# A change to a kernel

A Trainium2 kernel in raw Bass. Each change is traced through the code before it is run; then its result is given, and at the end why.

## The inputs

From the reference program:

~~~python
kernel_name = 'mk_flamingo_gated_d1_seqx_r8_3654a6'
~~~

The reference program's inputs, by name, type and shape:

~~~text
x: float32 [8, 128, 256]
ctx_2048: float32 [8, 128, 256]
g_xattn: float32 [1]
g_ffn: float32 [1]
L0_xattn_w: float32 [256]
L0_xattn_u: float32 [256]
L0_ffn_SU_ug: float32 [256]
L0_ffn_SU_dp: float32 [1024]
L0_ffn_Wscale_ug: float32 [2048]
L0_ffn_Wscale_dp: float32 [256]
L0_ffn_W_up: float32 [1024, 256]
L0_ffn_W_gate: float32 [1024, 256]
L0_ffn_W_down: float32 [256, 1024]
~~~

## The kernel

This version passes the check below. Parts that the changes do not touch are left out, as marked.

~~~python
from contextlib import ExitStack
import concourse.bass as bass
from concourse import mybir
F32 = mybir.dt.float32
F32R = mybir.dt.float32r
ALU = mybir.AluOpType
ACT = mybir.ActivationFunctionType
P = 128
NB = 8
C = 256
INTER = 1024
CT = C // P
JT = INTER // P
GB = 2
NG = NB // GB
GT = GB * P
PAD = P + 1
SLOTS = NG * JT
EPS = 1e-5
C_MAX, C_MIN = 56.0, -50.0
M_NEG, M_POS = 0.45, 0.05
SCALE_UG = C ** -0.5
SCALE_DP = INTER ** -0.5
V_W, V_U, V_SUG, V_SDP, V_SUP, V_SGATE, V_SOUT = 0, 2, 4, 6, 14, 22, 30
NV = 32
# ... lines 26 to 51 stand in the diff
            return stack.enter_context(nc.sbuf_tensor(name, shape, dt))
        def bank(name):
            return stack.enter_context(nc.psum_tensor(name, [P, 512], F32))
        def sem(name):
            return stack.enter_context(nc.semaphore(name))
        X = sb("X", [P, NB, C])
        V = sb("V", [P, NB, C])
        VR = sb("VR", [NV, P])
        VT = sb("VT", [P, NV])
        GATE = sb("GATE", [P, 2])
        TG = sb("TG", [P, 2])
        HI = sb("HI", [P, 2 * P])
        HP = sb("HP", [P, P], F32R)
        HN = sb("HN", [P, P], F32R)
        NI = sb("NI", [P, P], F32R)
        STEP = sb("STEP", [P, CT, GT])
        STEPR = sb("STEPR", [P, CT, GT], F32R)
# ... lines 69 to 74 stand in the diff
        MPOS = sb("MPOS", [P, CT])
        NEGM = sb("NEGM", [P, CT])
# ... lines 77 to 84 stand in the diff
        DN = sb("DN", [P, CT, JT, P])
        DB = sb("DB", [P, CT, JT, P])
        DTH = sb("DTH", [P, JT, C], F32R)
        DTL = sb("DTL", [P, JT, C], F32R)
        MH = sb("MH", [P, JT, C], F32R)
        ML = sb("ML", [P, JT, C], F32R)
        BS1, BS2 = (sb(n, [P, GB, 6]) for n in ("BS1", "BS2"))
        MV1, MV2 = (sb(n, [P, GB, 2]) for n in ("MV1", "MV2"))
        VE1, VE2, RS1, RS2 = (sb(n, [P, GB]) for n in ("VE1", "VE2", "RS1", "RS2"))
        XHAT = sb("XHAT", [P, GB, C])
        Z = sb("Z", [P, GB, C])
        EA = sb("EA", [P, NG, CT, GB, PAD])
        EV = sb("EV", [P, NG, CT, GB, PAD])
        SQ = sb("SQ", [P, CT, GB, PAD])
        SP_ = sb("SP_", [P, CT, GB, PAD])
        NUM, DEN, LND, R0, ERR, Y0, Y = (sb(n, [P, CT, GB, P]) for n in ("NUM", "DEN", "LND", "R0", "ERR", "Y0", "Y"))
        ZH = sb("ZH", [P, CT, GT], F32R)
        ZL = sb("ZL", [P, CT, GT], F32R)
        FH = sb("FH", [P, 2, CT, GT], F32R)
        FL = sb("FL", [P, 2, CT, GT], F32R)
        S = sb("S", [P, RING, GT])
        H = sb("H", [P, RING, GT])
        HH = sb("HH", [P, JT, GT], F32R)
        HL = sb("HL", [P, JT, GT], F32R)
        UG = [bank(f"UG{i}") for i in range(NBANKS)]
        OD = bank("OD")
        KZ = bank("KZ")
        VX = bank("VX")
        YB = bank("YB")
        IDENT = HI[:, P:2 * P]
        x_in = [sem(f"x{i}_in") for i in range(3)]
        ctx_in = [sem(f"ctx{i}_in") for i in range(3)]
# ... lines 117 to 129 stand in the diff
            "scanned", "mixed", "ln_ready", "r0_ready", "err_ready", "y0_ready", "y_ready", "y_turned"))
        x1_ready, stats2, mv2, ve2, rstd2, z_ready, z_turned, z_hi, z_lo, f_full, f_hi, f_lo = (sem(n) for n in (
            "x1_ready", "stats2", "mv2", "ve2", "rstd2", "z_ready", "z_turned", "z_hi", "z_lo", "f_full", "f_hi", "f_lo"))
        silu_ready, h_ready, h_hi, h_lo, down_full, out_ready = (sem(n) for n in (
            "silu_ready", "h_ready", "h_hi", "h_lo", "down_full", "out_ready"))
        x_v = x.rearrange("b p c -> p b c")
        ctx_v = ctx.rearrange("b p c -> p b c")
# ... lines 137 to 175 stand in the diff
        @block.sync
        def _(sp):
            def load_x(i):
                b = slice(GB * i, GB * (i + 1) if i < 2 else NB)
                sp.dma_start(X[:, b, :], x_v[:, b, :]).then_inc(x_in[i], 16)
            def load_ctx(i):
                b = slice(GB * i, GB * (i + 1) if i < 2 else NB)
                sp.dma_start(V[:, b, :], ctx_v[:, b, :]).then_inc(ctx_in[i], 16)
            load_x(0)
            sp.dma_start(VR[:, :], vecs).then_inc(vec_in, 16)
            sp.dma_start(HI[:, :], consts).then_inc(const_in, 16)
            sp.wait_ge(step_clear, 1)
            for r in (0, 32):
                sp.dma_start(STEP[r:r + CT, :, :].rearrange("p t n -> p (t n)"), steps).then_inc(step_in, 16)
            load_ctx(0)
            sp.dma_start(GATE[:, :], gates).then_inc(gate_in, 16)
            for h in range(2):
# ... lines 193 to 195 left out
                for m, w in enumerate((w_gate, w_up)):
                    j = slice(h * JT // 2, (h + 1) * JT // 2)
                    sp.dma_start(WN[:, m, j, :], w.rearrange("(t p) c -> p t c", p=P)[:, j, :]).then_inc(w_in[m, h], 16)
            for t in range(CT):
                sp.dma_start(DN[:, t, :, :], w_down.rearrange("(t p) (j q) -> p t j q", p=P, q=P)[:, t, :, :]).then_inc(wd_in[t], 16)
            load_x(2)
            load_ctx(2)
            for g in range(NG):
                sp.wait_ge(out_ready, g + 1)
                sp.dma_start(out_v[:, GB * g:GB * (g + 1), :], X[:, GB * g:GB * (g + 1), :]).then_inc(stored, 16)
            sp.wait_ge(stored, 16 * NG)
        @block.gpsimd
# ... lines 208 to 254 stand in the diff
                i.then_inc(a_ready, 1)
            def reciprocal(g):
                act.wait_ge(mixed, 2 * g + 1)
                act.activation(LND[:, :, :, :], DEN[:, :, :, :], ACT.Ln).then_inc(ln_ready, 1)
# ... lines 259 to 339 stand in the diff
                    i = dve.tensor_scalar(dst[:, b, :], X[:, GB * g + b, :], MV[:, b, 0:1], RS[:, b:b + 1], ALU.subtract, ALU.mult)
                i.then_inc(ready, 1)
            def stage(name, g):
                if name == "stats1":
# ... lines 344 to 382 stand in the diff
                                             scalar=2.0, in1=Y0[:, :, :, :].rearrange("p t b q -> p (t b q)"), op0=ALU.subtract,
                                             op1=ALU.mult).then_inc(y_ready, 1)
                elif name == "residual":
                    dve.wait_ge(y_turned, g + 1)
                    xg = X[:, GB * g:GB * (g + 1), :]
# ... lines 388 to 398 stand in the diff
                    i.then_inc(z_lo, 1)
                elif name == "fwht":
                    dve.wait_ge(f_hi, g + 1)
# ... lines 402 to 469 stand in the diff
                    dve.wait_ge(alpha, 2)
                if q >= RING:
# ... lines 472 to 490 stand in the diff
                            pe.matmul(KZ[:, t * GT + b * P:t * GT + (b + 1) * P], XHAT[:, b, t * P:(t + 1) * P], IDENT, is_transpose=True,
                                      start=(t == 0 and b == 0), stop=False, skip_group_check=True)
                    if g == 0:
                        pe.wait_ge(wplus, 3)
                        pe.wait_ge(steps_r, 1)
# ... lines 496 to 506 stand in the diff
                    i.then_inc(v_turned, 1)
                elif name == "y":
                    pe.wait_ge(y_ready, g + 1)
                    for b in range(GB):
                        for t in range(CT):
# ... lines 512 to 531 stand in the diff
            def prep(item):
# ... lines 533 to 538 stand in the diff
                    return
# ... lines 540 to 545 stand in the diff
                        src = WN[:, m, j0 + i, t * P:(t + 1) * P] if kind == "w" else DB[:, t, 2 * n + i, :]
                        a = pe.transpose(fill(item)[:, o:o + P], src, IDENT) if item not in LO_ON_ACT else pe.matmul(
                            fill(item)[:, o:o + P], src, IDENT, is_transpose=True, start=(o == 0), stop=False, skip_group_check=True)
# ... lines 549 to 581 stand in the diff
                    for t in range(CT):
                        for w, f in ((WTH, FH), (WTH, FL), (WTL, FH)):
                            a = pe.matmul(fill(("up", q))[:, m * GT:(m + 1) * GT], w[:, m, j, t, :], f[:, g % 2, t, :], start=(n == 0), stop=(n == 5))
                            n += 1
                a.then_inc(bank_full, 1)
            def down(q):
                g, j = divmod(q, JT)
# ... lines 589 to 611 stand in the diff
                down(q)
def hadamard(n):
    import numpy as np
# ... lines 615 to 618 left out
def kernel(**inputs):
# ... lines 620 to 622 left out
    flat = ("L0_xattn_w", "L0_xattn_u", "L0_ffn_SU_ug", "L0_ffn_SU_dp", "L0_ffn_Wscale_ug", "L0_ffn_Wscale_dp")
    arrays = {
        "x": np.ascontiguousarray(inputs["x"]),
        "ctx": np.ascontiguousarray(inputs["ctx_2048"]),
        "vecs": np.concatenate([np.asarray(inputs[n]) for n in flat]).reshape(NV, P),
        "gates": np.ascontiguousarray(np.broadcast_to(np.concatenate([np.asarray(inputs["g_xattn"]), np.asarray(inputs["g_ffn"])]), (P, 2))),
        "consts": np.ascontiguousarray(np.concatenate([hadamard(P), np.eye(P, dtype=np.float32)], axis=1)),
        "steps": np.kron(np.eye(CT, dtype=np.float32), np.tile(np.arange(P, dtype=np.float32), GB)),
# ... lines 631 to 640 left out
~~~

## The check

Each version is built for the chip and then run in the instruction-level simulator with its race detector on. The run must end, and the outputs must be finite and agree with the reference within bounds. A version can fail by a data race, a semaphore race, a deadlock, NaN or inf, wrong values, a read of memory that it has not written, or a refusal by the build. The simulator fills memory that was never written with NaN and refuses most reads of bytes that still belong to an earlier tile.

## Change 1, to the kernel above

~~~diff
--- before.py
+++ after.py
@@ -26,26 +26,48 @@
 NBANKS = 4
 LAG = 5
 RING = 4
-W_FILLS = [("w", n) for n in range(2 * JT // 2)]
-SLOT_FILLS = {1: [("d", 0), ("d", 1)], 2: [("d", 2), ("d", 3)], 3: [("m", 0), ("m", 1)], 4: [("m", 2), ("m", 3)]}
-ORDER = list(W_FILLS)
-for q in range(SLOTS):
-    ORDER += [("up", q)] + SLOT_FILLS.get(q, [])
+PE_STAGES = {
+    -1: [("keys", 0), ("values", 0), ("w", 0), ("w", 1), ("w_rest", 1), ("w", 2), ("w", 3), ("w_rest", 3), ("y", 0), ("keys", 1), ("w", 4), ("w", 5),
+         ("w_rest", 5), ("turn", 0), ("fwht", 0), ("w", 6), ("w", 7), ("w_rest", 7)],
+    0: [("values", 1)],
+    2: [("d", 0), ("d", 1)], 3: [("keys", 2), ("values", 2), ("d", 2), ("d", 3)], 4: [("y", 1), ("m", 0), ("m", 1)], 5: [("m", 2), ("m", 3)],
+    6: [("turn", 1)], 7: [("fwht", 1)],
+    10: [("keys", 3), ("values", 3)], 11: [("y", 2)], 14: [("turn", 2)], 15: [("fwht", 2)],
+    18: [("y", 3)], 20: [("turn", 3)], 22: [("fwht", 3)]}
+ACT_STAGES = {
+    -1: [("setup", 0), ("keys", 0), ("log_table", 0), ("w_hi", 0), ("recip", 0), ("w_hi", 1), ("w_lo", 1), ("w_hi", 2), ("w_hi", 3), ("w_lo", 3),
+         ("keys", 1), ("silu_table", 0), ("w_hi", 4), ("w_hi", 5), ("w_lo", 5), ("turn", 0), ("fwht", 0), ("w_hi", 6)],
+    0: [("w_hi", 7), ("w_lo", 7)], 1: [("scale", 1)],
+    2: [("d_hi", 0), ("d_hi", 1)], 3: [("exp_block", (1, 2)), ("d_hi", 2), ("d_hi", 3)], 4: [("m_hi", 0), ("m_hi", 1)], 5: [("m_hi", 2), ("m_hi", 3)],
+    6: [("turn", 1)], 7: [("fwht", 1)],
+    10: [("exp_block", (2, 3))], 14: [("turn", 2)], 15: [("fwht", 2)],
+    17: [("exp_block", (3, None))], 20: [("turn", 3)], 22: [("fwht", 3)]}
+DVE_STAGES = {
+    -1: [("stats1", 0), ("norm1", 0), ("setup", 0), ("scan_a", 0), ("mix_den", 0), ("av", 0), ("scan_av", 0), ("mix_num", 0), ("quotient", 0),
+         ("w_lo", 0), ("residual", 0), ("norm2", 0), ("stats1", 1), ("norm1", 1), ("w_lo", 2), ("turn", 0), ("w_lo", 4), ("fwht", 0), ("w_lo", 6)],
+    0: [("av", 1)], 1: [("fly", 0), ("fly", 1)], 2: [("fly", 2), ("scan_a", 1), ("mix_den", 1), ("d_lo", 0), ("d_lo", 1)],
+    3: [("scan_av", 1), ("mix_num", 1), ("stats1", 2), ("norm1", 2), ("d_lo", 2), ("d_lo", 3)], 4: [("quotient", 1), ("m_lo", 0), ("m_lo", 1)],
+    5: [("residual", 1), ("m_lo", 2), ("m_lo", 3), ("norm2", 1)], 6: [("turn", 1)], 7: [("av", 2), ("fwht", 1)],
+    8: [("scan_a", 2), ("mix_den", 2)], 9: [("stats1", 3), ("norm1", 3)], 10: [("scan_av", 2), ("mix_num", 2)], 11: [("quotient", 2)],
+    12: [("residual", 2)], 13: [("norm2", 2)], 14: [("av", 3), ("turn", 2)], 15: [("fwht", 2), ("scan_a", 3), ("mix_den", 3)],
+    16: [("scan_av", 3), ("mix_num", 3)], 18: [("quotient", 3)], 19: [("residual", 3), ("norm2", 3)], 20: [("turn", 3)], 22: [("fwht", 3)]}
+POOL_STAGES = {
+    -1: [("rstd1", 0), ("setup", 0), ("error", 0), ("rstd2", 0), ("scale", 0), ("fly", 0), ("rstd1", 1), ("fly", 1), ("fly", 2)],
+    2: [("rstd1", 2)], 3: [("error", 1)], 4: [("rstd2", 1)], 9: [("rstd1", 3)], 10: [("error", 2)], 11: [("rstd2", 2)],
+    17: [("error", 3)], 18: [("rstd2", 3)]}
+def stages(table):
+    return [item for q in range(-1, SLOTS) for item in table.get(q, [])]
+ORDER = []
+for q in range(-1, SLOTS):
+    if q >= 0:
+        ORDER.append(("up", q))
+    ORDER += [item for item in PE_STAGES.get(q, []) if item[0] in ("w", "d", "m")]
 INDEX = {item: n for n, item in enumerate(ORDER)}
-LO_ON_ACT = {("w", n) for n in (1, 3, 5, 7)}
-PE_SLOTS = {1: [("keys", 2)], 4: [("y", 1)], 6: [("turn", 1)], 7: [("fwht", 1)],
-            9: [("keys", 3)], 11: [("y", 2)], 13: [("turn", 2)], 14: [("fwht", 2)],
-            17: [("y", 3)], 19: [("turn", 3)], 20: [("fwht", 3)]}
-ACT_SLOTS = {2: [("exp_block", (1, 2))], 6: [("turn", 1)], 7: [("fwht", 1)],
-             9: [("exp_block", (2, 3))], 13: [("turn", 2)], 14: [("fwht", 2)],
-             15: [("exp_block", (3, None))], 19: [("turn", 3)], 20: [("fwht", 3)]}
-DVE_SLOTS = {0: [("stats1", 2), ("scan", 1)], 1: [("norm1", 2)], 2: [("av", 2)], 3: [("quotient", 1)], 4: [("residual", 1)],
-             5: [("norm2", 1)], 6: [("turn", 1)], 7: [("fwht", 1), ("stats1", 3)],
-             8: [("scan", 2), ("norm1", 3)], 9: [("av", 3)], 10: [("quotient", 2)], 11: [("residual", 2)],
-             12: [("norm2", 2)], 13: [("turn", 2), ("scan", 3)], 14: [("fwht", 2)],
-             16: [("quotient", 3)], 17: [("residual", 3)], 18: [("norm2", 3)], 19: [("turn", 3)], 20: [("fwht", 3)]}
-POOL_SLOTS = {0: [("rstd1", 2)], 3: [("quotient", 1)], 4: [("rstd2", 1)], 7: [("rstd1", 3)],
-              10: [("quotient", 2)], 11: [("rstd2", 2)], 16: [("quotient", 3)], 17: [("rstd2", 3)]}
+KZ_FILLS = [item for item in stages(PE_STAGES) if item[0] in ("keys", "turn")]
+VX_FILLS = [item for item in stages(PE_STAGES) if item[0] in ("values", "fwht")]
+HI_ON_ACT = [(name[0], n) for name, n in stages(ACT_STAGES) if name.endswith("_hi")]
+LO_ON_ACT = [(name[0], n) for name, n in stages(ACT_STAGES) if name.endswith("_lo")]
+LO_ON_DVE = [(name[0], n) for name, n in stages(DVE_STAGES) if name.endswith("_lo")]
 def build(nc, x, ctx, vecs, gates, consts, steps, w_up, w_gate, w_down, out):
     with ExitStack() as stack:
         def sb(name, shape, dt=F32):
@@ -69,6 +91,7 @@
         NEGW = sb("NEGW", [CT, P])
         WPLUS = sb("WPLUS", [P, P], F32R)
         DEC = sb("DEC", [P, CT])
+        NHALF = sb("NHALF", [P, GB])
         SUMU = sb("SUMU", [P, CT])
         CUR = sb("CUR", [P, CT])
         RATIO = sb("RATIO", [P, CT])
@@ -77,8 +100,6 @@
         D = sb("D", [P, CT, GB, PAD])
         ALPHA = sb("ALPHA", [P, JT])
         OUTS = sb("OUTS", [P, CT])
-        NHALF = sb("NHALF", [P, GB])
-        EPST = sb("EPST", [P, GB])
         WN = sb("WN", [P, 2, JT, C])
         WTH = sb("WTH", [P, 2, JT, CT, P], F32R)
         WTL = sb("WTL", [P, 2, JT, CT, P], F32R)
@@ -117,13 +138,14 @@
         const_in, vec_in, step_in, gate_in, stored = (sem(n) for n in ("const_in", "vec_in", "step_in", "gate_in", "stored"))
         w_in = {(m, h): sem(f"w{m}{h}_in") for m in range(2) for h in range(2)}
         wd_in = [sem(f"wd{t}_in") for t in range(CT)]
-        step_clear, plus_clear, pads, halves, d_clear = (sem(n) for n in ("step_clear", "plus_clear", "pads", "halves", "d_clear"))
+        step_clear, plus_clear, pads, d_clear, half = (sem(n) for n in ("step_clear", "plus_clear", "pads", "d_clear", "half"))
         vecs_turned, vecs_kept, tanh_gate, decay_ready, c_ready, m_ready, ratio_ready, decay_set = (sem(n) for n in (
             "vecs_turned", "vecs_kept", "tanh_gate", "decay_ready", "c_ready", "m_ready", "ratio_ready", "decay_set"))
         consts_r, wplus, steps_r, alpha, outs = (sem(n) for n in ("consts_r", "wplus", "steps_r", "alpha", "outs"))
         bank_full, rest_full = sem("bank_full"), sem("rest_full")
         bank_hi, lo_on_act, bank_read = sem("bank_hi"), sem("lo_on_act"), sem("bank_read")
-        wd_scaled, fly_pool, fly_dve = sem("wd_scaled"), sem("fly_pool"), sem("fly_dve")
+        wd_scaled = [sem(f"wd{t}_scaled") for t in range(CT)]
+        fly_pool, fly_dve = sem("fly_pool"), sem("fly_dve")
         stats1, mv1, ve1, rstd1, xhat, k_turned, v_turned, a_ready, av_ready = (sem(n) for n in (
             "stats1", "mv1", "ve1", "rstd1", "xhat", "k_turned", "v_turned", "a_ready", "av_ready"))
         scanned, mixed, ln_ready, r0_ready, err_ready, y0_ready, y_ready, y_turned = (sem(n) for n in (
@@ -137,39 +159,36 @@
         out_v = out.rearrange("b p c -> p b c")
         def fill(item):
             return UG[INDEX[item] % NBANKS]
-        def n_act_lo(upto):
-            return sum(i in LO_ON_ACT for i in ORDER[:upto])
-        def n_dve_read(upto):
-            return sum(i[0] != "up" and i not in LO_ON_ACT for i in ORDER[:upto])
+        def wait_lo(eng, item):
+            if item in LO_ON_ACT:
+                eng.wait_ge(lo_on_act, LO_ON_ACT.index(item) + 1)
+            else:
+                eng.wait_ge(bank_read, LO_ON_DVE.index(item) + 1)
         def wait_bank_free(eng, item):
-            n = INDEX[item] - NBANKS + 1
-            if n > 0:
-                last = ORDER[n - 1]
-                if last in LO_ON_ACT:
-                    eng.wait_ge(lo_on_act, n_act_lo(n))
-                elif last[0] == "up":
+            n = INDEX[item] - NBANKS
+            if n >= 0:
+                last = ORDER[n]
+                if last[0] == "up":
                     eng.wait_ge(h_ready, last[1] + 1)
                 else:
-                    eng.wait_ge(bank_read, n_dve_read(n))
+                    wait_lo(eng, last)
         def n_hi(item):
-            return sum(i[0] != "up" for i in ORDER[:INDEX[item] + 1])
+            return HI_ON_ACT.index(item) + 1
         def parts(item):
             kind, n = item
             if kind == "w":
                 m, j = n % 2, 2 * (n // 2)
                 return [t[:, m, j:j + 2, :, :].rearrange("p j t q -> p (j t q)") for t in (WTH, WTL)]
             return [t[:, 2 * n:2 * n + 2, :].rearrange("p j c -> p (j c)") for t in ((DTH, DTL) if kind == "d" else (MH, ML))]
-        def butterflies(eng, t, done):
-            def stage(step):
-                src, dst = (DN, DB) if step % 2 == 0 else (DB, DN)
-                s, d = (a[:, t, :, :].rearrange("p (n two h) q -> p n two (h q)", two=2, h=1 << step) for a in (src, dst))
-                if step == 0:
-                    eng.wait_ge(wd_scaled, t + 1)
-                else:
-                    eng.wait_ge(done, 2 * step)
-                eng.tensor_tensor(d[:, :, 0, :], s[:, :, 0, :], s[:, :, 1, :], ALU.add).then_inc(done, 1)
-                eng.tensor_tensor(d[:, :, 1, :], s[:, :, 0, :], s[:, :, 1, :], ALU.subtract).then_inc(done, 1)
-            return stage
+        def fly(eng, t, done, step):
+            src, dst = (DN, DB) if step % 2 == 0 else (DB, DN)
+            s, d = (a[:, t, :, :].rearrange("p (n two h) q -> p n two (h q)", two=2, h=1 << step) for a in (src, dst))
+            if step == 0:
+                eng.wait_ge(wd_scaled[t], 1)
+            else:
+                eng.wait_ge(done, 2 * step)
+            eng.tensor_tensor(d[:, :, 0, :], s[:, :, 0, :], s[:, :, 1, :], ALU.add).then_inc(done, 1)
+            eng.tensor_tensor(d[:, :, 1, :], s[:, :, 0, :], s[:, :, 1, :], ALU.subtract).then_inc(done, 1)
         def arrival(g):
             return min(g, 2)
         block = stack.enter_context(nc.Block())
@@ -208,47 +227,48 @@
         def _(pool):
             pool.memset(STEP[:, :, :], 0.0).then_inc(step_clear, 1)
             pool.memset(WPLUS[:, :].bitcast(F32), 0.0).then_inc(plus_clear, 1)
-            pool.memset(NHALF[:, :], -0.5).then_inc(halves, 1)
-            pool.memset(EPST[:, :], EPS).then_inc(halves, 1)
+            pool.memset(NHALF[:, :], -0.5).then_inc(half, 1)
             pool.memset(D[:, :, :, :], 0.0).then_inc(d_clear, 1)
             pool.memset(EA[:, :, :, :, 0:1], 0.0).then_inc(pads, 1)
             pool.memset(EV[:, :, :, :, 0:1], 0.0).then_inc(pads, 1)
             def stage(name, g):
-                if name in ("rstd1", "rstd2"):
-                    mv, MV, ve, VE, rs, RS = (mv1, MV1, ve1, VE1, rstd1, RS1) if name == "rstd1" else (mv2, MV2, ve2, VE2, rstd2, RS2)
-                    pool.wait_ge(mv, g + 1)
-                    pool.tensor_tensor(VE[:, :], MV[:, :, 1], EPST[:, :], ALU.add).then_inc(ve, 1)
+                if name == "setup":
+                    pool.wait_ge(d_clear, 1)
+                    pool.wait_ge(decay_ready, 2)
+                    for t in range(CT):
+                        pool.tensor_scalar(D[:, t, :, 1:PAD], D[:, t, :, 1:PAD], 1.0, DEC[:, t:t + 1], ALU.mult, ALU.add).then_inc(decay_set, 1)
+                    pool.wait_ge(tanh_gate, 2)
+                    pool.tensor_scalar(OUTS[:, :], VT[:, V_SOUT:V_SOUT + CT], TG[:, 1:2], 1.0, ALU.mult, ALU.mult).then_inc(outs, 1)
+                    pool.tensor_scalar(ALPHA[:, :], VT[:, V_SUP:V_SUP + JT], SCALE_DP, 1.0, ALU.mult, ALU.mult).then_inc(alpha, 1)
+                    pool.wait_ge(alpha, 1)
+                    pool.tensor_tensor(ALPHA[:, :], ALPHA[:, :], VT[:, V_SDP:V_SDP + JT], ALU.mult).then_inc(alpha, 1)
+                elif name in ("rstd1", "rstd2"):
+                    ve, VE, rstd, RS = (ve1, VE1, rstd1, RS1) if name == "rstd1" else (ve2, VE2, rstd2, RS2)
+                    pool.wait_ge(half, 1)
                     pool.wait_ge(ve, g + 1)
-                    pool.tensor_tensor(RS[:, :], VE[:, :], NHALF[:, :], ALU.pow).then_inc(rs, 1)
-                else:
+                    pool.tensor_tensor(RS[:, :], VE[:, :], NHALF[:, :], ALU.pow).then_inc(rstd, 1)
+                elif name == "error":
                     pool.wait_ge(r0_ready, g + 1)
-                    pool.tensor_tensor(Y0[:, :, :, :], NUM[:, :, :, :], R0[:, :, :, :], ALU.mult).then_inc(y0_ready, 1)
-            pool.wait_ge(halves, 2)
-            stage("rstd1", 0)
-            pool.wait_ge(d_clear, 1)
-            pool.wait_ge(decay_ready, 2)
-            for t in range(CT):
-                pool.tensor_scalar(D[:, t, :, 1:PAD], D[:, t, :, 1:PAD], 1.0, DEC[:, t:t + 1], ALU.mult, ALU.add).then_inc(decay_set, 1)
-            pool.wait_ge(tanh_gate, 2)
-            pool.tensor_scalar(OUTS[:, :], VT[:, V_SOUT:V_SOUT + CT], TG[:, 1:2], 1.0, ALU.mult, ALU.mult).then_inc(outs, 1)
-            pool.tensor_scalar(ALPHA[:, :], VT[:, V_SUP:V_SUP + JT], SCALE_DP, 1.0, ALU.mult, ALU.mult).then_inc(alpha, 1)
-            pool.wait_ge(alpha, 1)
-            pool.tensor_tensor(ALPHA[:, :], ALPHA[:, :], VT[:, V_SDP:V_SDP + JT], ALU.mult).then_inc(alpha, 1)
-            stage("rstd1", 1)
-            fly = butterflies(pool, 0, fly_pool)
-            fly(0)
-            stage("rstd2", 0)
-            fly(1)
-            fly(2)
-            for q in range(SLOTS):
-                pool.wait_ge(h_hi, q + 1)
-                pool.tensor_tensor(HL[:, q % JT, :], H[:, q % RING, :], HH[:, q % JT, :].bitcast(F32), ALU.subtract).then_inc(h_lo, 1)
-                for name, g in POOL_SLOTS.get(q, []):
+                    pool.tensor_tensor(ERR[:, :, :, :], DEN[:, :, :, :], R0[:, :, :, :], ALU.mult).then_inc(err_ready, 1)
+                elif name == "scale":
+                    pool.wait_ge(outs, 1)
+                    pool.wait_ge(wd_in[g], 16)
+                    pool.tensor_scalar(DN[:, g, :, :], DN[:, g, :, :], OUTS[:, g:g + 1], 1.0, ALU.mult, ALU.mult).then_inc(wd_scaled[g], 1)
+                elif name == "fly":
+                    fly(pool, 0, fly_pool, g)
+            for q in range(-1, SLOTS):
+                if q >= 0:
+                    pool.wait_ge(h_hi, q + 1)
+                    pool.tensor_tensor(HL[:, q % JT, :], H[:, q % RING, :], HH[:, q % JT, :].bitcast(F32), ALU.subtract).then_inc(h_lo, 1)
+                for name, g in POOL_STAGES.get(q, []):
                     stage(name, g)
         @block.scalar
         def _(act):
             def keys(g):
                 act.wait_ge(k_turned, g + 1)
+                if g == 0:
+                    act.wait_ge(m_ready, 2)
+                    act.wait_ge(pads, 1)
                 for t in range(CT):
                     i = act.activation(EA[:, g, t, :, 1:PAD], KZ[:, t * GT:(t + 1) * GT].rearrange("p (b q) -> p b q", b=GB),
                                        ACT.Exp, bias=NEGM[:, t:t + 1])
@@ -259,81 +279,78 @@
                 act.wait_ge(ln_ready, g + 1)
                 act.activation(R0[:, :, :, :], LND[:, :, :, :], ACT.Exp, scale=-1.0).then_inc(r0_ready, 1)
             def stage(name, g):
-                if name == "exp_block":
+                if name == "setup":
+                    act.preload_act_table_set("exp_and_others")
+                    act.wait_ge(const_in, 16)
+                    act.activation(HP[:, :], HI[:, 0:P], ACT.Copy).then_inc(consts_r, 1)
+                    act.activation(HN[:, :], HI[:, 0:P], ACT.Copy, scale=-1.0).then_inc(consts_r, 1)
+                    act.activation(NI[:, :], IDENT, ACT.Copy, scale=-1.0).then_inc(consts_r, 1)
+                    act.wait_ge(decay_ready, 1)
+                    act.activation(DEC[:, :], DEC[:, :], ACT.Exp).then_inc(decay_ready, 1)
+                    act.wait_ge(gate_in, 16)
+                    act.activation(TG[:, 0:1], GATE[:, 0:1], ACT.Tanh, scale=-1.0).then_inc(tanh_gate, 1)
+                    act.activation(TG[:, 1:2], GATE[:, 1:2], ACT.Tanh).then_inc(tanh_gate, 1)
+                    act.wait_ge(c_ready, 3)
+                    act.activation(RATIO[:, :], CUR[:, :], ACT.Exp).then_inc(ratio_ready, 1)
+                elif name == "keys":
+                    keys(g)
+                elif name == "recip":
+                    reciprocal(g)
+                elif name == "log_table":
+                    act.preload_act_table_set("natural_log_exp_and_others")
+                elif name == "silu_table":
+                    act.preload_act_table_set("silu_and_others")
+                elif name == "exp_block":
                     act.preload_act_table_set("natural_log_exp_and_others")
                     reciprocal(g[0])
                     if g[1] is not None:
                         keys(g[1])
                     act.preload_act_table_set("silu_and_others")
+                elif name == "scale":
+                    act.wait_ge(outs, 1)
+                    act.wait_ge(wd_in[g], 16)
+                    act.activation(DN[:, g, :, :], DN[:, g, :, :], ACT.Copy, scale=OUTS[:, g:g + 1]).then_inc(wd_scaled[g], 1)
+                elif name.endswith("_hi"):
+                    item = (name[0], g)
+                    act.wait_ge(bank_full, INDEX[item] + 1)
+                    act.activation(parts(item)[0], fill(item)[:, :], ACT.Copy).then_inc(bank_hi, 1)
+                elif name.endswith("_lo"):
+                    item = (name[0], g)
+                    act.wait_ge(rest_full, LO_ON_ACT.index(item) + 1)
+                    act.activation(parts(item)[1], fill(item)[:, :], ACT.Copy).then_inc(lo_on_act, 1)
                 elif name == "turn":
                     act.wait_ge(z_turned, g + 1)
                     for t in range(CT):
-                        i = act.activation(ZH[:, t, :], KZ[:, t * GT:(t + 1) * GT], ACT.Copy, scale=VT[:, V_SUG + t:V_SUG + t + 1])
-                    i.then_inc(z_hi, 1)
+                        act.activation(ZH[:, t, :], KZ[:, t * GT:(t + 1) * GT], ACT.Copy, scale=VT[:, V_SUG + t:V_SUG + t + 1]).then_inc(z_hi, 1)
                 elif name == "fwht":
                     act.wait_ge(f_full, g + 1)
                     act.activation(FH[:, g % 2, :, :], VX[:, :].rearrange("p (t n) -> p t n", t=CT), ACT.Copy, scale=SCALE_UG).then_inc(f_hi, 1)
-            def prep_hi(item):
-                act.wait_ge(bank_full, INDEX[item] + 1)
-                act.activation(parts(item)[0], fill(item)[:, :], ACT.Copy).then_inc(bank_hi, 1)
-            def prep_lo(item):
-                act.wait_ge(rest_full, n_act_lo(INDEX[item] + 1))
-                act.activation(parts(item)[1], fill(item)[:, :], ACT.Copy).then_inc(lo_on_act, 1)
-            def prep(n):
-                prep_hi(W_FILLS[n])
-                prep_hi(W_FILLS[n + 1])
-                prep_lo(W_FILLS[n + 1])
-            act.preload_act_table_set("exp_and_others")
-            act.wait_ge(gate_in, 16)
-            act.activation(TG[:, 0:1], GATE[:, 0:1], ACT.Tanh, scale=-1.0).then_inc(tanh_gate, 1)
-            act.activation(TG[:, 1:2], GATE[:, 1:2], ACT.Tanh).then_inc(tanh_gate, 1)
-            act.preload_act_table_set("natural_log_exp_and_others")
-            act.wait_ge(decay_ready, 1)
-            act.activation(DEC[:, :], DEC[:, :], ACT.Exp).then_inc(decay_ready, 1)
-            act.wait_ge(c_ready, 3)
-            act.activation(RATIO[:, :], CUR[:, :], ACT.Exp).then_inc(ratio_ready, 1)
-            act.wait_ge(m_ready, 2)
-            act.wait_ge(pads, 1)
-            keys(0)
-            prep(0)
-            prep_hi(W_FILLS[2])
-            reciprocal(0)
-            prep_hi(W_FILLS[3])
-            prep_lo(W_FILLS[3])
-            keys(1)
-            act.wait_ge(outs, 1)
-            act.wait_ge(wd_in[0], 16)
-            act.activation(DN[:, 0, :, :], DN[:, 0, :, :], ACT.Copy, scale=OUTS[:, 0:1]).then_inc(wd_scaled, 1)
-            prep(4)
-            act.preload_act_table_set("silu_and_others")
-            stage("turn", 0)
-            act.wait_ge(wd_in[1], 16)
-            act.activation(DN[:, 1, :, :], DN[:, 1, :, :], ACT.Copy, scale=OUTS[:, 1:2]).then_inc(wd_scaled, 1)
-            stage("fwht", 0)
-            prep(6)
             def hi(q):
                 act.wait_ge(h_ready, q + 1)
                 act.activation(HH[:, q % JT, :], H[:, q % RING, :], ACT.Copy).then_inc(h_hi, 1)
-            for q in range(SLOTS):
+            def gate(q):
                 j = q % JT
                 act.wait_ge(bank_full, INDEX["up", q] + 1)
                 act.activation(S[:, q % RING, :], fill(("up", q))[:, 0:GT], ACT.Silu, scale=VT[:, V_SGATE + j:V_SGATE + j + 1]).then_inc(silu_ready, 1)
                 if q:
                     hi(q - 1)
-                for item in SLOT_FILLS.get(q, []):
-                    prep_hi(item)
-                for name, g in ACT_SLOTS.get(q, []):
+            for q in range(-1, SLOTS):
+                if q >= 0:
+                    gate(q)
+                for name, g in ACT_STAGES.get(q, []):
                     stage(name, g)
             hi(SLOTS - 1)
         @block.vector
         def _(dve):
-            def statistics(g, BS, stats, MV, mv):
+            def statistics(g, BS, stats, MV, mv, VE, ve):
                 for b in range(GB):
                     dve.bn_stats(BS[:, b, :], X[:, GB * g + b, :]).then_inc(stats, 1)
                 dve.wait_ge(stats, (g + 1) * GB)
                 for b in range(GB):
                     i = dve.bn_aggr(MV[:, b, :], BS[:, b, :])
                 i.then_inc(mv, 1)
+                dve.wait_ge(mv, g + 1)
+                dve.tensor_scalar(VE[:, :], MV[:, :, 1], EPS, None, ALU.add).then_inc(ve, 1)
             def normalise(g, dst, MV, RS, rstd, ready):
                 dve.wait_ge(rstd, g + 1)
                 for b in range(GB):
@@ -344,39 +361,43 @@
                     dve.wait_ge(x_in[arrival(g)], 16)
                     if g:
                         dve.wait_ge(xhat, g)
-                    statistics(g, BS1, stats1, MV1, mv1)
+                    statistics(g, BS1, stats1, MV1, mv1, VE1, ve1)
                 elif name == "norm1":
                     if g:
                         dve.wait_ge(k_turned, g)
                     normalise(g, XHAT, MV1, RS1, rstd1, xhat)
                 elif name == "av":
+                    if g == 0:
+                        dve.wait_ge(pads, 2)
                     dve.wait_ge(v_turned, g + 1)
                     dve.wait_ge(a_ready, g + 1)
                     dve.tensor_tensor(EV[:, g, :, :, 1:PAD].rearrange("p t b q -> p (t b) q"), EA[:, g, :, :, 1:PAD].rearrange("p t b q -> p (t b) q"),
                                       VX[:, :].rearrange("p (n q) -> p n q", q=P), ALU.mult).then_inc(av_ready, 1)
-                elif name == "scan":
+                elif name in ("scan_a", "scan_av"):
+                    n, ready, src, dst = (0, a_ready, EA, SQ) if name == "scan_a" else (1, av_ready, EV, SP_)
+                    if g == 0:
+                        dve.wait_ge(decay_set, 2)
+                    else:
+                        dve.wait_ge(mixed, 2 * g - 1 + n)
+                    dve.wait_ge(ready, g + 1)
                     flat = "p t b q -> p (t b q)"
-                    if g:
-                        dve.wait_ge(mixed, 2 * g)
-                    for src, dst in ((EA, SQ), (EV, SP_)):
-                        if src is EV:
-                            dve.wait_ge(av_ready, g + 1)
-                        dve.tensor_tensor_scan(dst[:, :, :, :].rearrange(flat), D[:, :, :, :].rearrange(flat), src[:, g, :, :, :].rearrange(flat),
-                                               0.0, ALU.mult, ALU.add).then_inc(scanned, 1)
-                    if g:
+                    dve.tensor_tensor_scan(dst[:, :, :, :].rearrange(flat), D[:, :, :, :].rearrange(flat), src[:, g, :, :, :].rearrange(flat),
+                                           0.0, ALU.mult, ALU.add).then_inc(scanned, 1)
+                elif name in ("mix_den", "mix_num"):
+                    n, dst, cur, state = (0, DEN, EA, SQ) if name == "mix_den" else (1, NUM, EV, SP_)
+                    if g == 0:
+                        dve.wait_ge(ratio_ready, 1)
+                    else:
                         dve.wait_ge(y_ready, g)
-                    for n, (dst, cur, state) in enumerate(((DEN, EA, SQ), (NUM, EV, SP_))):
-                        dve.wait_ge(scanned, 2 * g + n + 1)
-                        for t in range(CT):
-                            i = dve.scalar_tensor_tensor(out=dst[:, t, :, :], in0=cur[:, g, t, :, 1:PAD], scalar=RATIO[:, t:t + 1],
-                                                         in1=state[:, t, :, 0:P], op0=ALU.mult, op1=ALU.add)
-                        i.then_inc(mixed, 1)
+                    dve.wait_ge(scanned, 2 * g + n + 1)
+                    for t in range(CT):
+                        i = dve.scalar_tensor_tensor(out=dst[:, t, :, :], in0=cur[:, g, t, :, 1:PAD], scalar=RATIO[:, t:t + 1],
+                                                     in1=state[:, t, :, 0:P], op0=ALU.mult, op1=ALU.add)
+                    i.then_inc(mixed, 1)
                 elif name == "quotient":
                     dve.wait_ge(r0_ready, g + 1)
-                    dve.tensor_tensor(ERR[:, :, :, :], DEN[:, :, :, :], R0[:, :, :, :], ALU.mult).then_inc(err_ready, 1)
-                    if g == 0:
-                        dve.wait_ge(mixed, 2)
-                        dve.tensor_tensor(Y0[:, :, :, :], NUM[:, :, :, :], R0[:, :, :, :], ALU.mult).then_inc(y0_ready, 1)
+                    dve.wait_ge(mixed, 2 * g + 2)
+                    dve.tensor_tensor(Y0[:, :, :, :], NUM[:, :, :, :], R0[:, :, :, :], ALU.mult).then_inc(y0_ready, 1)
                     dve.wait_ge(err_ready, g + 1)
                     dve.wait_ge(y0_ready, g + 1)
                     dve.scalar_tensor_tensor(out=Y[:, :, :, :].rearrange("p t b q -> p (t b q)"), in0=ERR[:, :, :, :].rearrange("p t b q -> p (t b q)"),
@@ -388,11 +409,11 @@
                     dve.scalar_tensor_tensor(out=xg, in0=YB[:, :].rearrange("p (b c) -> p b c", b=GB), scalar=TG[:, 0:1], in1=xg,
                                              op0=ALU.mult, op1=ALU.add).then_inc(x1_ready, 1)
                     dve.wait_ge(x1_ready, g + 1)
-                    statistics(g, BS2, stats2, MV2, mv2)
+                    statistics(g, BS2, stats2, MV2, mv2, VE2, ve2)
                 elif name == "norm2":
                     normalise(g, Z, MV2, RS2, rstd2, z_ready)
                 elif name == "turn":
-                    dve.wait_ge(z_hi, g + 1)
+                    dve.wait_ge(z_hi, CT * (g + 1))
                     for t in range(CT):
                         i = dve.scalar_tensor_tensor(out=ZL[:, t, :], in0=KZ[:, t * GT:(t + 1) * GT], scalar=VT[:, V_SUG + t:V_SUG + t + 1],
                                                      in1=ZH[:, t, :].bitcast(F32), op0=ALU.mult, op1=ALU.subtract)
@@ -402,68 +423,41 @@
                     dve.scalar_tensor_tensor(out=FL[:, g % 2, :, :].rearrange("p t n -> p (t n)"), in0=VX[:, :], scalar=SCALE_UG,
                                              in1=FH[:, g % 2, :, :].rearrange("p t n -> p (t n)").bitcast(F32),
                                              op0=ALU.mult, op1=ALU.subtract).then_inc(f_lo, 1)
-            def prep_lo(item):
-                if item in LO_ON_ACT:
-                    return
-                dve.wait_ge(bank_hi, n_hi(item))
-                hi, lo = parts(item)
-                dve.tensor_tensor(lo, fill(item)[:, :], hi.bitcast(F32), ALU.subtract).then_inc(bank_read, 1)
-            stage("stats1", 0)
-            dve.wait_ge(vecs_turned, 1)
-            dve.tensor_copy(VT[:, :], YB[:, 0:NV]).then_inc(vecs_kept, 1)
-            dve.wait_ge(vec_in, 16)
-            dve.tensor_scalar(NEGW[:, :], VR[V_W:V_W + CT, :], 0.0, -1.0, ALU.max, ALU.mult).then_inc(wplus, 1)
-            dve.wait_ge(vecs_kept, 1)
-            dve.tensor_scalar(SUMU[:, :], VT[:, V_W:V_W + CT], 0.0, None, ALU.max).then_inc(c_ready, 1)
-            dve.tensor_scalar(DEC[:, :], VT[:, V_W:V_W + CT], 0.0, None, ALU.min).then_inc(decay_ready, 1)
-            stage("norm1", 0)
-            dve.wait_ge(c_ready, 1)
-            dve.tensor_tensor(SUMU[:, :], SUMU[:, :], VT[:, V_U:V_U + CT], ALU.add).then_inc(c_ready, 1)
-            dve.wait_ge(wplus, 1)
-            dve.wait_ge(plus_clear, 1)
-            dve.tensor_copy(WPLUS[0:CT, :], NEGW[:, :]).then_inc(wplus, 1)
-            dve.wait_ge(c_ready, 2)
-            dve.tensor_scalar(CUR[:, :], SUMU[:, :], C_MAX, C_MIN, ALU.min, ALU.max).then_inc(c_ready, 1)
-            dve.wait_ge(wplus, 2)
-            dve.tensor_tensor(WPLUS[32:32 + CT, :], NEGW[:, :], WPLUS[0:CT, :].bitcast(F32), ALU.subtract).then_inc(wplus, 1)
-            dve.wait_ge(c_ready, 3)
-            dve.tensor_scalar(MPOS[:, :], CUR[:, :], 0.0, -M_POS, ALU.max, ALU.mult).then_inc(m_ready, 1)
-            dve.wait_ge(step_in, 32)
-            dve.tensor_copy(STEPR[:, :, :], STEP[:, :, :]).then_inc(steps_r, 1)
-            dve.wait_ge(m_ready, 1)
-            dve.scalar_tensor_tensor(out=NEGM[:, :], in0=CUR[:, :], scalar=-M_NEG, in1=MPOS[:, :], op0=ALU.mult, op1=ALU.add).then_inc(m_ready, 1)
-            dve.wait_ge(const_in, 16)
-            dve.tensor_copy(HP[:, :], HI[:, 0:P]).then_inc(consts_r, 1)
-            dve.tensor_scalar(HN[:, :], HI[:, 0:P], -1.0, None, ALU.mult).then_inc(consts_r, 1)
-            dve.tensor_scalar(NI[:, :], HI[:, P:2 * P], -1.0, None, ALU.mult).then_inc(consts_r, 1)
-            dve.wait_ge(pads, 2)
-            stage("av", 0)
-            dve.wait_ge(decay_set, 2)
-            dve.wait_ge(ratio_ready, 1)
-            stage("scan", 0)
-            stage("stats1", 1)
-            stage("quotient", 0)
-            stage("norm1", 1)
-            prep_lo(W_FILLS[0])
-            stage("residual", 0)
-            prep_lo(W_FILLS[2])
-            stage("norm2", 0)
-            stage("av", 1)
-            prep_lo(W_FILLS[4])
-            stage("turn", 0)
-            fly = butterflies(dve, 1, fly_dve)
-            fly(0)
-            stage("fwht", 0)
-            prep_lo(W_FILLS[6])
-            fly(1)
-            fly(2)
+                elif name == "fly":
+                    fly(dve, 1, fly_dve, g)
+                elif name.endswith("_lo"):
+                    item = (name[0], g)
+                    dve.wait_ge(bank_hi, n_hi(item))
+                    hi, lo = parts(item)
+                    dve.tensor_tensor(lo, fill(item)[:, :], hi.bitcast(F32), ALU.subtract).then_inc(bank_read, 1)
+            def setup():
+                dve.wait_ge(vecs_turned, 1)
+                dve.tensor_copy(VT[:, :], YB[:, 0:NV]).then_inc(vecs_kept, 1)
+                dve.wait_ge(vec_in, 16)
+                dve.tensor_scalar(NEGW[:, :], VR[V_W:V_W + CT, :], 0.0, -1.0, ALU.max, ALU.mult).then_inc(wplus, 1)
+                dve.wait_ge(vecs_kept, 1)
+                dve.tensor_scalar(DEC[:, :], VT[:, V_W:V_W + CT], 0.0, None, ALU.min).then_inc(decay_ready, 1)
+                dve.wait_ge(wplus, 1)
+                dve.wait_ge(plus_clear, 1)
+                dve.tensor_copy(WPLUS[0:CT, :], NEGW[:, :]).then_inc(wplus, 1)
+                dve.tensor_scalar(SUMU[:, :], VT[:, V_W:V_W + CT], 0.0, None, ALU.max).then_inc(c_ready, 1)
+                dve.wait_ge(wplus, 2)
+                dve.tensor_tensor(WPLUS[32:32 + CT, :], NEGW[:, :], WPLUS[0:CT, :].bitcast(F32), ALU.subtract).then_inc(wplus, 1)
+                dve.wait_ge(step_in, 32)
+                dve.tensor_copy(STEPR[:, :, :], STEP[:, :, :]).then_inc(steps_r, 1)
+                dve.wait_ge(c_ready, 1)
+                dve.tensor_tensor(SUMU[:, :], SUMU[:, :], VT[:, V_U:V_U + CT], ALU.add).then_inc(c_ready, 1)
+                dve.wait_ge(c_ready, 2)
+                dve.tensor_scalar(CUR[:, :], SUMU[:, :], C_MAX, C_MIN, ALU.min, ALU.max).then_inc(c_ready, 1)
+                dve.wait_ge(c_ready, 3)
+                dve.tensor_scalar(MPOS[:, :], CUR[:, :], 0.0, -M_POS, ALU.max, ALU.mult).then_inc(m_ready, 1)
+                dve.wait_ge(m_ready, 1)
+                dve.scalar_tensor_tensor(out=NEGM[:, :], in0=CUR[:, :], scalar=-M_NEG, in1=MPOS[:, :], op0=ALU.mult, op1=ALU.add).then_inc(m_ready, 1)
             def out(g):
                 dve.wait_ge(down_full, g + 1)
                 xg = X[:, GB * g:GB * (g + 1), :]
                 dve.tensor_tensor(xg, OD[:, :].rearrange("p (b c) -> p b c", b=GB), xg, ALU.add).then_inc(out_ready, 1)
-            for q in range(SLOTS):
-                if q >= JT + LAG and (q - LAG) % JT == 0:
-                    out((q - LAG) // JT - 1)
+            def hidden(q):
                 j = q % JT
                 dve.wait_ge(silu_ready, q + 1)
                 if q == 0:
@@ -472,19 +466,27 @@
                     dve.wait_ge(h_lo, q - RING + 1)
                 dve.scalar_tensor_tensor(out=H[:, q % RING, :], in0=S[:, q % RING, :], scalar=ALPHA[:, j:j + 1], in1=fill(("up", q))[:, GT:2 * GT],
                                          op0=ALU.mult, op1=ALU.mult).then_inc(h_ready, 1)
-                for item in SLOT_FILLS.get(q, []):
-                    prep_lo(item)
-                for name, g in DVE_SLOTS.get(q, []):
-                    stage(name, g)
+            for q in range(-1, SLOTS):
+                if q >= JT + LAG and (q - LAG) % JT == 0:
+                    out((q - LAG) // JT - 1)
+                if q >= 0:
+                    hidden(q)
+                for name, g in DVE_STAGES.get(q, []):
+                    if name == "setup":
+                        setup()
+                    else:
+                        stage(name, g)
             out(NG - 1)
         @block.tensor
         def _(pe):
+            def wait_read(item, fills):
+                n = fills.index(item)
+                if n:
+                    name, g = fills[n - 1]
+                    pe.wait_ge({"keys": a_ready, "turn": z_lo, "values": av_ready, "fwht": f_lo}[name], g + 1)
             def stage(name, g):
                 if name == "keys":
-                    if g:
-                        pe.wait_ge(a_ready, g)
-                    if g > 1:
-                        pe.wait_ge(z_lo, g - 1)
+                    wait_read(("keys", g), KZ_FILLS)
                     pe.wait_ge(xhat, g + 1)
                     for t in range(CT):
                         for b in range(GB):
@@ -496,11 +498,9 @@
                     for t in range(CT):
                         i = pe.matmul(KZ[:, t * GT:(t + 1) * GT], WPLUS[:, :], STEPR[:, t, :], start=False, stop=True, skip_group_check=True)
                     i.then_inc(k_turned, 1)
+                elif name == "values":
                     pe.wait_ge(ctx_in[arrival(g)], 16)
-                    if g:
-                        pe.wait_ge(av_ready, g)
-                    if g > 1:
-                        pe.wait_ge(f_lo, g - 1)
+                    wait_read(("values", g), VX_FILLS)
                     for t in range(CT):
                         for b in range(GB):
                             i = pe.transpose(VX[:, t * GT + b * P:t * GT + (b + 1) * P], V[:, GB * g + b, t * P:(t + 1) * P], IDENT)
@@ -512,20 +512,21 @@
                             i = pe.transpose(YB[:, b * C + t * P:b * C + (t + 1) * P], Y[:, t, b, :], IDENT)
                     i.then_inc(y_turned, 1)
                 elif name == "turn":
-                    pe.wait_ge(a_ready, min(g + 2, NG))
+                    wait_read(("turn", g), KZ_FILLS)
                     pe.wait_ge(z_ready, g + 1)
                     for t in range(CT):
                         for b in range(GB):
                             i = pe.transpose(KZ[:, t * GT + b * P:t * GT + (b + 1) * P], Z[:, b, t * P:(t + 1) * P], IDENT)
                     i.then_inc(z_turned, 1)
                 elif name == "fwht":
-                    pe.wait_ge(av_ready, min(g + 2, NG))
-                    pe.wait_ge(z_hi, g + 1)
+                    wait_read(("fwht", g), VX_FILLS)
                     for o in range(CT):
                         for n, part in enumerate((ZH, ZL)):
                             if n == 1 and o == 0:
                                 pe.wait_ge(z_lo, g + 1)
                             for t in range(CT):
+                                if n == 0 and o == 0:
+                                    pe.wait_ge(z_hi, CT * g + t + 1)
                                 i = pe.matmul(VX[:, o * GT:(o + 1) * GT], (HN if o and t else HP)[:, :], part[:, t, :],
                                               start=(n == 0 and t == 0), stop=(n == 1 and t == CT - 1))
                     i.then_inc(f_full, 1)
@@ -533,6 +534,9 @@
                 kind, n = item
                 wait_bank_free(pe, item)
                 if kind == "m":
+                    if n == 0:
+                        pe.wait_ge(consts_r, 3)
+                    wait_lo(pe, ("d", n))
                     for h, part in enumerate((DTH, DTL)):
                         i = pe.matmul(fill(item)[:, :], HP[:, :], part[:, 2 * n:2 * n + 2, :].rearrange("p j c -> p (j c)"), start=(h == 0), stop=(h == 1))
                     i.then_inc(bank_full, 1)
@@ -540,6 +544,9 @@
                 m, j0 = n % 2, 2 * (n // 2)
                 if kind == "w":
                     pe.wait_ge(w_in[m, j0 // (JT // 2)], 16)
+                elif n == 0:
+                    pe.wait_ge(fly_pool, 6)
+                    pe.wait_ge(fly_dve, 6)
                 for i in range(2):
                     for t in range(CT):
                         o = (i * CT + t) * P
@@ -549,33 +556,15 @@
                 a.then_inc(bank_full, 1)
             def take_hi_off(item):
                 pe.wait_ge(bank_hi, n_hi(item))
+                pe.wait_ge(consts_r, 3)
                 pe.matmul(fill(item)[:, :], NI[:, :], parts(item)[0], start=False, stop=True, skip_group_check=True).then_inc(rest_full, 1)
-            def prep_pair(n):
-                prep(W_FILLS[n])
-                prep(W_FILLS[n + 1])
-                take_hi_off(W_FILLS[n + 1])
-            pe.wait_ge(const_in, 16)
-            pe.wait_ge(vec_in, 16)
-            pe.transpose(YB[:, 0:NV], VR[:, :], HI[0:NV, P:P + NV]).then_inc(vecs_turned, 1)
-            stage("keys", 0)
-            pe.wait_ge(consts_r, 3)
-            prep_pair(0)
-            prep(W_FILLS[2])
-            prep(W_FILLS[3])
-            stage("y", 0)
-            take_hi_off(W_FILLS[3])
-            stage("keys", 1)
-            prep_pair(4)
-            stage("turn", 0)
-            stage("fwht", 0)
-            prep_pair(6)
             def up(q):
                 g, j = divmod(q, JT)
                 if j == 0:
                     pe.wait_ge(f_lo, g + 1)
-                if q == 0:
-                    pe.wait_ge(lo_on_act, n_act_lo(len(W_FILLS)))
-                    pe.wait_ge(bank_read, n_dve_read(len(W_FILLS)))
+                if q < JT and j % 2 == 0:
+                    wait_lo(pe, ("w", j))
+                    wait_lo(pe, ("w", j + 1))
                 wait_bank_free(pe, ("up", q))
                 for m in range(2):
                     n = 0
@@ -589,23 +578,27 @@
                 pe.wait_ge(h_lo, q + 1)
                 if j == 0 and g:
                     pe.wait_ge(out_ready, g)
-                if q == 0:
-                    pe.wait_ge(bank_read, n_dve_read(INDEX["m", JT // 2 - 1] + 1))
+                if q < JT and j % 2 == 0:
+                    wait_lo(pe, ("m", j // 2))
                 for b in range(GB):
                     for n, (h, m) in enumerate(((HH, MH), (HH, ML), (HL, MH))):
                         a = pe.matmul(OD[:, b * C:(b + 1) * C], h[:, j, b * P:(b + 1) * P], m[:, j, :],
                                       start=(j == 0 and b == 0 and n == 0), stop=(j == JT - 1 and n == 2), skip_group_check=True)
                 if j == JT - 1:
                     a.then_inc(down_full, 1)
-            for q in range(SLOTS):
-                up(q)
-                for item in SLOT_FILLS.get(q, []):
-                    if item == ("d", 0):
-                        pe.wait_ge(fly_pool, 6)
-                        pe.wait_ge(fly_dve, 6)
-                    prep(item)
-                for name, g in PE_SLOTS.get(q, []):
-                    stage(name, g)
+            pe.wait_ge(const_in, 16)
+            pe.wait_ge(vec_in, 16)
+            pe.transpose(YB[:, 0:NV], VR[:, :], HI[0:NV, P:P + NV]).then_inc(vecs_turned, 1)
+            for q in range(-1, SLOTS):
+                if q >= 0:
+                    up(q)
+                for name, g in PE_STAGES.get(q, []):
+                    if name == "w_rest":
+                        take_hi_off(("w", g))
+                    elif name in ("w", "d", "m"):
+                        prep((name, g))
+                    else:
+                        stage(name, g)
                 if q >= LAG:
                     down(q - LAG)
             for q in range(SLOTS - LAG, SLOTS):
~~~

### Trace

1. Hunks in order.
 - Stage tables replace the slot tables. `ORDER`, `KZ_FILLS`, `VX_FILLS`, `HI_ON_ACT`, `LO_ON_ACT` and `LO_ON_DVE` are derived from them.
 - `NHALF` moves and `EPST` goes.
 - `halves` becomes `half`, and `wd_scaled` becomes one semaphore per `t`.
 - `wait_lo`, `wait_bank_free`, `n_hi` and `fly` are rewritten.
 - Pool: setup moves into a stage; it now does ERR and the scaling of `DN[:, 0]`; epsilon leaves it.
 - ACT: writes HP, HN and NI; `z_hi` counts per `t`; one loop from q = -1.
 - DVE: writes VE1/VE2; scan and mix are split; setup is a function; one loop.
 - PE: "keys" and "values" are split, `wait_read` is new, `w_rest` is a stage, weight waits are spread over slots, one loop.

2. `ORDER` by hand. At q = -1 the items with kind w, d or m are w0 to w7, since `("w_rest", n)` fails `item[0] in ("w", "d", "m")`. So w0..w7 have indices 0..7, up0 = 8, up1 = 9, up2 = 10, d0 = 11, d1 = 12, up3 = 13, d2 = 14, d3 = 15, up4 = 16, m0 = 17, m1 = 18, up5 = 19, m2 = 20, m3 = 21, up6 = 22. PE issues fills in that order, so `bank_full` reaches index + 1 as each lands.

3. Banks. w4 reuses w0's bank and waits `bank_read` 1. d0 (11) reuses w7's and waits `lo_on_act` 4. d1 waits `h_ready` 1. up8 (24) reuses m2's. In each case the last reader's semaphore is used, because `h_ready` follows the Silu through `silu_ready`, and `_lo` follows `_hi`. Bank reuse is covered.

4. VX fills on PE: values0, fwht0, values1, values2, fwht1, values3, fwht2, fwht3. `wait_read` gives av_ready 1, f_lo 1, av_ready 2, av_ready 3, f_lo 2, av_ready 4, f_lo 3. The f_lo reader waits `f_hi`, so ACT's read is included. KZ fills: keys0, keys1, turn0, keys2, turn1, keys3, turn2, turn3, waiting a_ready 1, a_ready 2, z_lo 1, a_ready 3, z_lo 2, a_ready 4, z_lo 3. Both banks are safe against overwriting.

5. Are the EA pads ordered before scan_a 0, now that `dve.wait_ge(pads, 2)` sits in "av"? ACT's `keys(0)` has `act.wait_ge(pads, 1)`, and the Pool's first `pads` increment is the EA memset. DVE then waits `a_ready` 1. The chain closes this; EV is covered by the wait in "av", before scan_av 0.

6. SQ/SP_ reuse: scan_a(1) waits mixed 1 (mix_den 0) and scan_av(1) waits mixed 2. `mixed` rises on DVE alone, in the order den0, num0, den1, num1. DEN has two outside readers, Ln on ACT and ERR on Pool; mix_den(g) waits `y_ready` g, and that quotient had waited `r0_ready` and `err_ready`. No race there.

7. VE1: DVE rewrites it for g after `dve.wait_ge(xhat, g)`, which followed `rstd1` g, so the Pool's read is finished. VE2 for g comes after norm2(g-1), which waited `rstd2`. The operands `(VE, MV[:, :, 1], EPS, None, ALU.add)` have the same [P, GB] shape on both sides and lie in SBUF.

8. Pool setup reads VT after `decay_ready` 2; that came from ACT, which waited on DVE's increment made after `vecs_kept`. `fly(pool, 0, fly_pool, g)` uses g as the step: step 0 waits `wd_scaled[0]`, raised by the Pool's own scale, then `fly_pool` 2 and 4. PE waits 6 and 6 before d0. This is ordered, and no operand is in PSUM.

9. Now the cross-engine walk of the prologue.
 - PE: keys0, values0, w0, w1, w_rest1, w2, w3, w_rest3, y0, keys1, w4, w5, w_rest5, turn0, fwht0, w6, w7, w_rest7.
 - ACT: setup, keys0, log_table, w_hi0, recip0, w_hi1, w_lo1, w_hi2, w_hi3, w_lo3, keys1, silu_table, w_hi4, w_hi5, w_lo5, turn0, fwht0, w_hi6.
 
 w_rest1 waits bank_hi 2, which ACT reaches after recip0; recip0 needs mixed 1 from DVE, whose scan_a0 and mix_den0 need a_ready 1, decay_set 2 and ratio_ready 1. All of these are earlier in their own streams. w_rest3 needs bank_hi 4; y0 needs y_ready 1 from quotient0, where ERR comes from Pool after setup. keys1 needs xhat 2: stats1 1, Pool rstd1 1 and norm1 1 follow residual0 and norm2 0, whose inputs are y_turned 1 and rstd2 1. No cycle so far. w5 reuses w1's bank and needs lo_on_act 1, reached early.

10. The end of the prologue. Does w_rest7 find its high part? PE's table for -1 ends `("w", 6), ("w", 7), ("w_rest", 7)]`. `take_hi_off` issues `pe.wait_ge(bank_hi, n_hi(item))`, with `n_hi` = `HI_ON_ACT.index(("w", 7)) + 1`. `HI_ON_ACT` starts w0, w1, ..., w6, w7, so the wait is for 8.
 `bank_hi` is incremented only in ACT's `_hi` branch. ACT's table for -1 ends with `("fwht", 0), ("w_hi", 6)]`, making seven increments. The eighth is in `0: [("w_hi", 7), ("w_lo", 7)]`.

11. Where does ACT run slot 0's stages? Its loop is `for q in range(-1, SLOTS):` with `if q >= 0: gate(q)` ahead of `for name, g in ACT_STAGES.get(q, [])`. So gate(0) comes before w_hi7. gate(0) begins `act.wait_ge(bank_full, INDEX["up", q] + 1)`, that is 8 + 1 = 9.
 `bank_full` has eight increments from w0..w7; the ninth comes from up(0). PE's loop issues `up(q)` for q = 0 only after all of -1's stages, w_rest7 among them. values, keys, turn and fwht raise other semaphores, and the `take_hi_off` matmul raises `rest_full`.

12. So PE at w_rest7 waits for bank_hi 8 with the value at 7. ACT at gate(0) waits for bank_full 9 with the value at 8. Each engine has its own in-order stream, and the Trainium skill describes ACT's queue as strict FIFO; PE's early pull concerns weight loads only and does not pass a semaphore wait. Could another wait release the pair? up(0) would itself need w0 and w1 only, but it stands behind w_rest7 in PE's stream. Nothing else increments either semaphore. The cycle holds on every schedule.

13. The remaining places, briefly. `z_hi` per t: PE waits CT*g + t + 1, DVE waits CT*(g+1); consistent. HP/HN/NI now come from ACT, and `take_hi_off` waits `consts_r` 3 before fwht0 in PE's order. ACT's table sets cover tanh and exp, then ln and exp, then silu; Copy is a filler function that the Trainium skill puts in every set. The DVE flies in slots 1 and 2 lie beyond the stall.

14. Weighing: races and operand rules checked in steps 3 to 9 close with named waits. The only fault found is the circular wait between w_rest7 on PE and gate(0) on ACT, met at the end of the prologue on any timing. The forecast is that the run stops there without storing any output.

Verdict before the run: it deadlocks (chance of passing: 3 in 100).

### Result

The version deadlocked.

~~~text
DeadlockException: Deadlock detected!
simulate(): machine quiescent with 13 timeline(s) still parked — deadlock:
  Core 0: ACT waits for PE, PE waits for ACT.
  Core 0: ACT is stuck at I-258 (Activation, kernel.py:334): bank_full (Sem135) is 8 and must be >= 9. PE I-941 (Matmult, kernel.py:573) would add 1, but comes 15 instructions after I-924, where PE is stuck; 39 more instructions would add to it.
  Core 0: PE is stuck at I-924 (EventSemaphore, just before kernel.py:560): bank_hi (Sem137) is 7 and must be >= 8. ACT I-260 (Activation, kernel.py:316) would add 1, but comes 1 instruction after I-258, where ACT is stuck; 8 more instructions would add to it.
  Core 0: PL is stuck at I-120 (TensorTensor, kernel
~~~

## Trying a fix

Steps 10 to 12 found this cycle: PE I-924 waits at `w_rest` 7 for `bank_hi` 8, ACT I-258 in `gate(0)` for `bank_full` 9. The ACT stage `("w_hi", 7)` must precede `gate(0)`; moving it keeps PE's prologue order. The message is cut at PL.

~~~diff
--- before.py
+++ after.py
@@ -37,6 +37,6 @@
 ACT_STAGES = {
     -1: [("setup", 0), ("keys", 0), ("log_table", 0), ("w_hi", 0), ("recip", 0), ("w_hi", 1), ("w_lo", 1), ("w_hi", 2), ("w_hi", 3), ("w_lo", 3),
-         ("keys", 1), ("silu_table", 0), ("w_hi", 4), ("w_hi", 5), ("w_lo", 5), ("turn", 0), ("fwht", 0), ("w_hi", 6)],
-    0: [("w_hi", 7), ("w_lo", 7)], 1: [("scale", 1)],
+         ("keys", 1), ("silu_table", 0), ("w_hi", 4), ("w_hi", 5), ("w_lo", 5), ("turn", 0), ("fwht", 0), ("w_hi", 6), ("w_hi", 7)],
+    0: [("w_lo", 7)], 1: [("scale", 1)],
     2: [("d_hi", 0), ("d_hi", 1)], 3: [("exp_block", (1, 2)), ("d_hi", 2), ("d_hi", 3)], 4: [("m_hi", 0), ("m_hi", 1)], 5: [("m_hi", 2), ("m_hi", 3)],
     6: [("turn", 1)], 7: [("fwht", 1)],
~~~

`w_hi` 7 needs only `bank_full` 8, which PE raises before `w_rest` 7, so `bank_hi` reaches 8 and `up(0)` can follow. `HI_ON_ACT` keeps its order, and no count changes. `w_lo` 7 in slot 0 still precedes the need of `d` 0 for its bank. The remaining risk is a second fault in later slots that the stall hid; a walk of their waits shows no further cycle. Chance of passing: 86 in 100.

The patched version passed the check.

The passing run confirms that the cycle is gone and that no later wait stalled; the patched version was not run on a chip. The patch cures the fault by program order alone. It gives up the placing of `("w_hi", 7)` after `gate(0)` on ACT; `("w_lo", 7)` stays in slot 0. Moving `("w_rest", 7)` to PE's slot 0, behind `up(0)`, would be another place to mend (not run).

## Why change 1 failed

The rule comes from the code: each engine meets its waits in its own program order, so an increment placed behind a wait that it must release never comes.

In the kernel before the change, ACT's `prep(6)` ran both `_hi` copies and the `_lo` copy ahead of its slot loop, and PE's `prep_pair(6)` likewise stood ahead of PE's loop.

By the code's semaphore order a chip would hang too (not run).

The trace in hindsight. Steps 10 to 12 decide the case, and the result bears them out.

Step 12 holds a false phrase: "up(0) would itself need w0 and w1 only". `up(0)` also waits `f_lo` 1, and `wait_bank_free` for index 8 looks at index 4, w4, which needs `bank_read` 3. Its sentence "Nothing else increments either semaphore" is too wide as well: the message counts 39 further instructions that would add to `bank_full` and 8 to `bank_hi`, but all of them stand behind the two stuck waits. The circular wait is unaffected.

The failing run stopped with PE in the prologue and ACT at `gate(0)`, so it did not test the later-slot readings in steps 3, 4 and 6. The patched version ran through those slots and passed, which agrees with them.

To carry over. When per-engine stage tables replace hand-ordered code, compare the ends of the prologue lists: a producer moved past the slot's own first wait must not feed a consumer that stands, on another engine, ahead of the increment that releases that wait.
